# A change to a kernel

A Trainium2 kernel in Tile for eight cores. Each change is traced through the code before it is run; then its result is given, and at the end why.

## The inputs

From the reference program:

~~~python
kernel_name = 'mk_decoder_postln_d1_seqx_r8_cc8c5e'
~~~

The reference program's inputs, by name, type and shape, before any split over the cores:

~~~text
x: bfloat16 [32, 64, 256]
ctx_2048: bfloat16 [32, 64, 256]
L0_attn_w_project: bfloat16 [768, 256]
L0_attn_w_out: bfloat16 [256, 256]
L0_xattn_Wq: bfloat16 [64, 64]
L0_xattn_bq: bfloat16 [64]
L0_xattn_Wk: bfloat16 [64, 64]
L0_xattn_bk: bfloat16 [64]
L0_xattn_Wv: bfloat16 [64, 64]
L0_xattn_bv: bfloat16 [64]
L0_xattn_Wo: bfloat16 [64, 64]
L0_xattn_bo: bfloat16 [64]
L0_ffn_w1: bfloat16 [1024, 256]
L0_ffn_b1: bfloat16 [1024]
L0_ffn_ln_g: bfloat16 [1024]
L0_ffn_ln_b: bfloat16 [1024]
L0_ffn_w2: bfloat16 [256, 1024]
L0_ffn_b2: bfloat16 [256]
~~~

## The kernel

This version passes the check below.

~~~python
import math
import numpy as np
import ml_dtypes
import concourse.bass as bass
import concourse.tile as tile
from concourse import mybir
F32 = mybir.dt.float32
BF = mybir.dt.bfloat16
F16 = mybir.dt.float16
ACT = mybir.ActivationFunctionType
ALU = mybir.AluOpType
AX = mybir.AxisListType
EPS = 1e-5
MAGIC = 1536.0
WMAGIC = 192.0
SH = ("core_a", "core_b", "hbm")
def input_shard_spec():
    return {"x": (SH, None, None), "ctx_2048": (SH, None, None)}
def _consts():
    a = np.zeros((128, 192), np.float32)
    a[:, 0:128] = np.eye(128)
    k = np.arange(128) % 64
    a[:, 128:192] = np.where(k[:, None] > np.arange(64)[None, :], -1e9, 0.0)
    c = np.zeros((128, 512), np.float32)
    kc = 8
    inv = 1.0 / 10000.0 ** (np.arange(0, kc, 2, dtype=np.float32) / kc)
    f = np.arange(256, dtype=np.float32)[:, None] * inv[None, :].astype(np.float32)
    pos = np.concatenate([f, f], axis=-1)
    cos, sin = np.cos(pos).T, np.sin(pos).T
    c[:, 0:256] = np.tile(np.concatenate([cos, sin, cos, sin]), (4, 1))
    c[:, 256:512] = np.tile(np.concatenate([cos, cos, sin, sin]), (4, 1))
    R = np.zeros((8, 8), np.float32)
    for i in range(4):
        R[i, i + 4] = -1.0
        R[i + 4, i] = 1.0
    I8 = np.eye(8, dtype=np.float32)
    e = np.zeros((64, 640), np.float32)
    for h in range(8):
        for blk, (mq, mk) in enumerate([(I8, I8), (R, I8), (I8, R), (R, R)]):
            e[8 * h:8 * h + 8, 32 * h + 8 * blk:32 * h + 8 * blk + 8] = mq.T
            e[8 * h:8 * h + 8, 256 + 32 * h + 8 * blk:256 + 32 * h + 8 * blk + 8] = mk.T
    e[:, 512:576] = np.eye(64)
    e[:, 576:640] = np.eye(64)
    return [v.astype(ml_dtypes.bfloat16) for v in (a, c, e)]
def _constf():
    c = np.zeros((128, 4), np.float32)
    par = (np.arange(128) // 16) % 2
    c[:, 0] = par == 0
    c[:, 1] = par == 1
    c[:, 2] = -0.5
    return c
FLOOR = 1e-5 * math.sqrt(EPS)
def kernel(tc, ins, outs):
    nc = tc.nc
    out = outs[0][:, :, :]
    ins = {k: v[tuple(slice(None) for _ in v.shape)] for k, v in ins.items()}
    V, S, G, PE = nc.vector, nc.scalar, nc.gpsimd, nc.tensor
    ca, cc_, ce = _consts()
    ca_d = nc.inline_tensor(ca, name="kconst_a")
    cc_d = nc.inline_tensor(cc_, name="kconst_c")
    ce_d = nc.inline_tensor(ce, name="kconst_e")
    cf_d = nc.inline_tensor(_constf(), name="kconst_f")
    with tc.sbuf_pool(name="wp", bufs=1) as wp, \
         tc.sbuf_pool(name="work", bufs=2) as wk:
        def sb(name, shape, dt=BF):
            return wp.tile(shape, dt, name=name)
        ring = [0]
        def psS(dt=F32, n=1024, k=None):
            if k is None:
                k = ring[0] % 3
                ring[0] += 1
            return pools[0].tile([128, n], dt, name="psS%d" % k, tag="S%d" % k, bufs=1)
        def psm(shape, dt=F32, tag="M"):
            return pools[0].tile(shape, dt, name="ps" + tag, tag=tag, bufs=1)
        pools = [None]
        xs = sb("xs", [128, 2, 256])
        wpj = sb("wpj", [128, 6, 256])
        wou = sb("wou", [128, 2, 256])
        ca = sb("ca", [128, 192])
        ct = sb("ct", [128, 512])
        ce = sb("ce", [64, 640])
        cf = sb("cf", [128, 4], F32)
        cx = sb("cx", [128, 2, 256])
        wq = sb("wq", [64, 4, 64])
        bi = sb("bi", [64, 4])
        w1 = sb("w1", [128, 8, 256])
        w2 = sb("w2", [128, 2, 1024])
        b1z = sb("b1z", [128, 1024])
        lg = sb("lg", [128, 1024])
        lb = sb("lb", [128, 1024])
        b2 = sb("b2", [128, 256])
        SP = nc.sync
        wpv = ins["L0_attn_w_project"].rearrange("(c p) d -> p c d", p=128)
        SP.dma_start(out=ca[:], in_=ca_d[:, :])
        S.dma_start(out=wpj[:, 0:4], in_=wpv[:, 0:4])
        SP.dma_start(out=xs[:], in_=ins["x"].flatten_outer_dims().rearrange("(p q) d -> q p d", q=128))
        S.dma_start(out=wpj[:, 4:6], in_=wpv[:, 4:6])
        nc.scalar.preload_act_table_set("natural_log_exp_and_others")
        SP.dma_start(out=cf[:], in_=cf_d[:, :])
        SP.dma_start(out=ce[:], in_=ce_d[:, :])
        SP.dma_start(out=wou[:], in_=ins["L0_attn_w_out"].rearrange("(c p) d -> p c d", p=128))
        SP.dma_start(out=cx[:], in_=ins["ctx_2048"].flatten_outer_dims().rearrange("(p q) d -> q p d", q=128))
        SP.dma_start(out=ct[:], in_=cc_d[:, :])
        SP.dma_start(out=w1[:], in_=ins["L0_ffn_w1"].rearrange("(c p) d -> p c d", p=128))
        SP.dma_start(out=w2[:], in_=ins["L0_ffn_w2"].rearrange("(c p) d -> p c d", p=128))
        for i, n in ((1, "Wk"), (0, "Wq"), (2, "Wv"), (3, "Wo")):
            G.dma_start(out=wq[:, i, :], in_=ins["L0_xattn_" + n])
        with nc.allow_non_contiguous_dma(reason="bias columns"):
            for i, n in ((1, "bk"), (0, "bq"), (2, "bv"), (3, "bo")):
                G.dma_start(out=bi[:, i:i + 1], in_=ins["L0_xattn_" + n].unsqueeze(1))
        ident, maskn = ca[:, 0:128], ca[:, 128:192]
        trq, trk = ct[:, 0:256], ct[:, 256:512]
        eqk = [ce[:, 0:256], ce[:, 256:512]]
        dup64 = ce[:, 512:640]
        mh = cf[:, 2:3]
        vab = sb("vab", [128, 2, 2, 16, 17])
        wxT = sb("wxT", [128, 2, 2, 256])
        wbd = sb("wbd", [128, 2, 128])
        dz = [sb("dz%d" % p, [128, 128]) for p in range(2)]
        vpad = [sb("vpad%d" % p, [128, 2, 2, 1024]) for p in range(2)]
        onesf = sb("onesf", [128, 128], F32)
        wrm = sb("wrm", [128, 512])
        V.memset(wrm[:], 0.0)
        V.memset(vab[:], 0.0)
        for p in range(2):
            V.memset(vab[0:64, p, 0, :, 16:17], 1.0)
            V.memset(vab[64:128, p, 1, :, 16:17], 1.0)
        V.memset(wxT[:], 0.0)
        V.memset(wbd[:], 0.0)
        def vdiag(p, sc, bb, off):
            t = vpad[p][:, sc, bb, :]
            return bass.AP(t.tensor, t.offset + off, [list(t.ap[0]), [136, 8], [1, 8]])
        def vpad_init(p):
            G.memset(vpad[p][:].bitcast(F32), 0.0)
            for sc in range(2):
                for bb in range(2):
                    G.memset(vdiag(p, sc, bb, 64 * (1 - bb)), 1.0)
        vpad_init(0)
        vpad_init(1)
        G.memset(b1z[:].bitcast(F32), 0.0)
        G.memset(onesf[:], 1.0)
        for p in range(2):
            G.memset(dz[p][:], 0.0)
        SP.dma_start(out=b1z[0:1, :], in_=ins["L0_ffn_b1"].unsqueeze(0))
        SP.dma_start(out=lg[:], in_=ins["L0_ffn_ln_g"].partition_broadcast(128))
        SP.dma_start(out=lb[:], in_=ins["L0_ffn_ln_b"].partition_broadcast(128))
        SP.dma_start(out=b2[:], in_=ins["L0_ffn_b2"].partition_broadcast(128))
        xT = [sb("xT%d" % p, [128, 2, 128]) for p in range(2)]
        wpT = sb("wpT", [128, 2, 768])
        woT = sb("woT", [128, 2, 256])
        qT = [[sb("qT%d%d" % (p, e), [128, 2, 128]) for e in range(2)] for p in range(2)]
        kT = [sb("kT%d" % p, [128, 2, 128]) for p in range(2)]
        PT = [sb("PT%d" % p, [128, 4, 4, 64]) for p in range(2)]
        rcs = sb("rcs", [128, 2, 16, 1], F32)
        x1 = [sb("x1_%d" % p, [128, 256]) for p in range(2)]
        sts = {}
        def masks(p):
            sts[p] = [psm([128, 256], tag="B%d" % j) for j in range(4)]
            for j in range(4):
                PE.matmul(sts[p][j][:].rearrange("k (a q) -> k a q", a=4), ident,
                          maskn.unsqueeze(1).to_broadcast([128, 4, 64]), start=True, stop=False, skip_group_check=True)
        def trans4(dst, src):
            for dh in range(2):
                for c in range(2):
                    PE.transpose(dst[:, dh, c * 128:(c + 1) * 128], src[:, c, dh * 128:(dh + 1) * 128], ident)
        def x_trans(p, dst):
            for dh in range(2):
                PE.transpose(dst[:, dh, :], xs[:, p, dh * 128:(dh + 1) * 128], ident)
            V.tensor_copy(xT[p][:], dst)
        def proj(p, o_, b0):
            for c in range(2):
                for dh in range(2):
                    PE.matmul(o_[:, c, :], wpT[:, dh, b0 + c * 128:b0 + (c + 1) * 128], xT[p][:, dh, :], start=dh == 0, stop=dh == 1)
        def proj_v(p, o_):
            for dh in range(2):
                PE.matmul(o_, xT[p][:, dh, :], wpT[:, dh, 512:768], start=dh == 0, stop=dh == 1)
            cp = V.tensor_copy if p == 0 else S.copy
            cp(vab[0:64, p, 0, :, 0:16], o_[0:64].rearrange("q (h c) -> q h c", c=16))
            cp(vab[64:128, p, 1, :, 0:16], o_[64:128].rearrange("q (h c) -> q h c", c=16))
        def scores(p):
            for c in range(2):
                for par in range(2):
                    for bb in range(2):
                        for j in range(4):
                            o = (c * 2 + par) * 64
                            PE.matmul(sts[p][j][64 * bb:64 * bb + 64, o:o + 64],
                                      kT[p][32 * j:32 * j + 32, c, 64 * bb:64 * bb + 64],
                                      qT[p][par][32 * j:32 * j + 32, c, 64 * bb:64 * bb + 64],
                                      start=False, stop=True, skip_group_check=True)
            for j in range(4):
                S.activation(PT[p][:, j].rearrange("k a q -> k (a q)"), sts[p][j][:], ACT.Exp, scale=0.25)
        def layernorm(o, s, nm):
            st6 = wk.tile([128, 6], F32, name=nm + "_st")
            mv = wk.tile([128, 2], F32, name=nm + "_mv")
            ve = wk.tile([128, 1], F32, name=nm + "_ve")
            rs = wk.tile([128, 1], F32, name=nm + "_rs")
            V.bn_stats(st6[:], s)
            V.bn_aggr(mv[:], st6[:])
            V.tensor_scalar(ve[:], mv[:, 1:2], EPS, None, ALU.add)
            G.tensor_tensor(rs[:], ve[:], mh, ALU.pow)
            yield
            V.tensor_scalar(o, s, mv[:, 0:1], rs[:], ALU.subtract, ALU.mult)
            return mv, rs
        def self_tail(p, tags="MMM"):
            o = psm([128, 16, 17], tag=tags[0])
            for h in range(16):
                c, j, par = h // 8, (h % 8) // 2, h % 2
                for bb in range(2):
                    PE.matmul(o[64 * bb:64 * bb + 64, h], PT[p][:, j, c * 2 + par, :], vab[:, p, bb, h], start=True, stop=True)
            yield
            att = wk.tile([128, 16, 16], BF, name="att")
            V.reciprocal(rcs[:, p], o[:, :, 16:17])
            V.tensor_tensor(att[:], o[:, :, 0:16], rcs[:, p].to_broadcast([128, 16, 16]), ALU.mult)
            yield
            af = att[:].rearrange("q h c -> q (h c)")
            t = psm([128, 2, 128], BF, tag=tags[1])
            for dh in range(2):
                PE.transpose(t[:, dh, :], af[:, dh * 128:(dh + 1) * 128], ident)
            aT = wk.tile([128, 2, 128], BF, name="aT")
            V.tensor_copy(aT[:], t[:])
            yield
            t = psm([128, 256], tag=tags[2])
            for dh in range(2):
                PE.matmul(t[:], aT[:, dh, :], woT[:, dh, :], start=dh == 0, stop=dh == 1)
            s1 = wk.tile([128, 256], F32, name="s1")
            V.tensor_tensor(s1[:], t[:], xs[:, p, :], ALU.add)
            yield from layernorm(x1[p][:], s1[:], "ln1")
        bx = sb("bx", [128, 5], F32)
        bvd = sb("bvd", [128, 1])
        KS = [[sb("KS%d%d" % (p, g), [128, 2, 256]) for g in range(2)] for p in range(2)]
        QS = [[sb("QS%d%d" % (p, g), [128, 2, 256]) for g in range(2)] for p in range(2)]
        def cross_wx(i, t):
            for half in range(2):
                PE.matmul(t[64 * half:64 * half + 64, :], wq[:, i, :], eqk[i], start=True, stop=True)
            S.copy(wxT[0:64, i, 0, :], t[0:64, :])
            S.copy(wxT[64:128, i, 1, :], t[64:128, :])
        def cross_wbd(t):
            for i in range(2):
                for half in range(2):
                    PE.matmul(t[64 * half:64 * half + 64, i, :], wq[:, 2 + i, :], ident[0:64, 0:64], start=True, stop=True)
            S.copy(wbd[0:64, :, 0:64], t[0:64])
            S.copy(wbd[64:128, :, 64:128], t[64:128])
        def cross_bias(t):
            for i in range(2):
                for g in range(2):
                    PE.matmul(t[:, 2 * i + g:2 * i + g + 1], eqk[i][:, g * 128:(g + 1) * 128], bi[:, i:i + 1], start=True, stop=True)
            PE.matmul(t[:, 4:5], dup64, bi[:, 2:3], start=True, stop=True)
            S.copy(bx[:, 0:4], t[:, 0:4])
            S.copy(bvd[:], t[:, 4:5])
        def cross_bias_o(t):
            PE.matmul(t[:], wbd[:, 1, :], bvd[:], start=True, stop=False)
            PE.matmul(t[:], dup64, bi[:, 3:4], start=False, stop=True)
            S.copy(bx[:, 4:5], t[:])
        def rope_mm(t, i, g, src):
            for bb in range(2):
                PE.matmul(t[:, bb, :], wxT[:, i, bb, g * 128:(g + 1) * 128], src, start=True, stop=True)
        def ks_stt(p, g, t):
            V.scalar_tensor_tensor(KS[p][g][:], t, bx[:, 2 + g:3 + g], trk.unsqueeze(1).to_broadcast([128, 2, 256]), ALU.add, ALU.mult)
        def ks_evac(p, g, t):
            kb = wk.tile([128, 2, 256], BF, name="kb")
            S.activation(kb[:], t, ACT.Identity, bias=bx[:, 2 + g:3 + g])
            G.tensor_tensor(KS[p][g][:], kb[:], trk.unsqueeze(1).to_broadcast([128, 2, 256]), ALU.mult)
        def qs_evac(p, g, t, bbs=(0, 1)):
            for bb in bbs:
                V.scalar_tensor_tensor(QS[p][g][:, bb, :], t[:, bb, :], bx[:, g:g + 1], trq, ALU.add, ALU.mult)
        def v_mm(p, t):
            for sc in range(2):
                PE.matmul(t[:, sc].rearrange("p b c -> p (b c)"), cx[:, p, sc * 128:(sc + 1) * 128], wbd[:, 0, :], start=True, stop=True)
        def v_evac(p, t):
            for sc in range(2):
                for bb in range(2):
                    V.tensor_copy(vdiag(p, sc, bb, 64 * bb), t[:, sc, bb, :].rearrange("p (h c) -> p h c", c=8))
        isq = 1.0 / math.sqrt(8.0)
        Lden = sb("Lden", [128, 2, 256], F32)
        on = [sb("on%d" % p, [128, 256]) for p in range(2)]
        x2 = [sb("x2_%d" % p, [128, 256]) for p in range(2)]
        def norm_cols(p, bb, cs, acc):
            hi, lo = slice(64 * bb, 64 * bb + 64), slice(64 - 64 * bb, 128 - 64 * bb)
            r = wk.tile([128, 256], F32, name="rden")
            S.activation(Lden[hi, p, cs], acc[lo, bb, cs], ACT.Ln)
            S.activation(r[hi, cs], Lden[hi, p, cs], ACT.Exp, scale=-1.0)
            V.tensor_tensor(on[p][hi, cs], acc[hi, bb, cs], r[hi, cs], ALU.mult)
        accs = {}
        pend = []
        def flush():
            for p, bb, heads, pt, first, last in pend:
                if first:
                    if bb == 0:
                        accs[p] = psm([128, 2, 256], tag="A")
                acc = accs[p]
                for k, h in enumerate(heads):
                    for sc in range(2):
                        PE.matmul(acc[:, bb, :], vpad[p][:, sc, bb, h * 128:(h + 1) * 128], pt[:, k, sc, :],
                                  start=first and k == 0 and sc == 0, stop=last and k == 1 and sc == 1)
                if last:
                    norms.append((p, bb, slice(0, 256), acc))
            pend.clear()
        norms = []
        def run_norms():
            for a_ in norms:
                norm_cols(*a_)
            norms.clear()
        def batch(p, bb, g, mid=None):
            st = [psS().rearrange("s (j c t) -> s j c t", j=2, c=2) for _ in range(2)]
            for sc in range(2):
                for j in range(4):
                    PE.matmul(st[j // 2][:, j % 2, sc, :], KS[p][g][32 * j:32 * j + 32, bb, sc * 128:(sc + 1) * 128],
                              QS[p][g][32 * j:32 * j + 32, bb, :], start=True, stop=True)
            items = []
            for u in range(2):
                pt = wk.tile([128, 2, 2, 256], BF, name="pt", bufs=6)
                S.activation(pt[:], st[u][:], ACT.Exp, scale=isq)
                if u == 0:
                    run_norms()
                h0 = g * 4 + 2 * u
                items.append((p, bb, (h0, h0 + 1), pt, h0 == 0, h0 == 6))
            if mid:
                mid()
            flush()
            pend.extend(items)
        lnst = {}
        def cross_tail(p):
            t = psm([128, 256])
            PE.matmul(t[:], wbd[:, 1, :], on[p][:], start=True, stop=True)
            s2 = wk.tile([128, 256], F32, name="s2")
            V.scalar_tensor_tensor(s2[:], t[:], bx[:, 4:5], x1[p][:], ALU.add, ALU.add)
            lnst[p] = yield from layernorm(x2[p][:], s2[:], "ln2")
        ws = sb("ws", [128, 4], F32)
        mw = sb("mw", [128, 2], F32)
        iw = sb("iw", [128, 2], F32)
        w1T = sb("w1T", [128, 2, 1024])
        w2T = sb("w2T", [128, 8, 256])
        identh = sb("identh", [128, 128], F16)
        wfl = [w1[:].rearrange("p c d -> p (c d)"), w2[:].rearrange("p c d -> p (c d)")]
        wz = [sb("wz%d" % i, [128, 2048]) for i in range(2)]
        def w_abs(i, eng, ks):
            for k in ks:
                aj = wk.tile([128, 1024], BF, name="aj")
                if eng is S:
                    S.activation(aj[:], wfl[i][:, k * 1024:(k + 1) * 1024], ACT.Abs, accum_out=ws[:, 2 * i + k:2 * i + k + 1])
                else:
                    V.tensor_reduce(ws[:, 2 * i + k:2 * i + k + 1], wfl[i][:, k * 1024:(k + 1) * 1024], AX.X, ALU.add, apply_absolute_value=True)
        def w_scale():
            t = psm([128, 4])
            PE.matmul(t[:], onesf[:], ws[:], start=True, stop=True)
            wt = wk.tile([128, 2], F32, name="wt")
            V.tensor_reduce(wt[:], t[:].rearrange("p (i k) -> p i k", k=2), AX.X, ALU.add)
            V.tensor_scalar(mw[:], wt[:], 1.0 / 262144.0, 1e-5, ALU.mult, ALU.max)
            V.reciprocal(iw[:], mw[:])
        def w_quant(i, k):
            ks = slice(k * 1024, (k + 1) * 1024)
            wc = wk.tile([128, 1024], BF, name="wc")
            V.tensor_scalar(wc[:], wfl[i][:, ks], iw[:, i:i + 1], WMAGIC, ALU.mult, ALU.add)
            V.tensor_scalar(wz[i][:, ks], wc[:], WMAGIC - 1.0, WMAGIC + 1.0, ALU.max, ALU.min)
        def w_trans(i, q, tag="M"):
            t = psm([128, 1024], BF, tag=tag)
            for c in range(8):
                if i == 0:
                    src = wz[0][:, c * 256 + q * 128:c * 256 + q * 128 + 128]
                else:
                    ic, dd = q * 4 + c // 2, c % 2
                    src = wz[1][:, dd * 1024 + ic * 128:dd * 1024 + ic * 128 + 128]
                PE.transpose(t[:, c * 128:(c + 1) * 128], src, ident)
            dst = w1T[:, q, :] if i == 0 else w2T[:, q * 4:(q + 1) * 4, :].rearrange("p c d -> p (c d)")
            V.tensor_scalar(dst, t[:], WMAGIC, None, ALU.subtract)
        every = sb("every", [128, 2, 8, 256])
        mine = sb("mine", [128, 2, 256])
        def col(nm):
            return wk.tile([128, 1], F32, name=nm)
        hs = [slice(0, 512), slice(512, 1024)]
        fst = [{}, {}]
        def ffn_quant(p):
            F = fst[p]
            mv, rs = lnst[p]
            ms, rr, am, tq, qs, a, dq, hdq, idq = [col("f%d" % i) for i in range(9)]
            V.tensor_reduce(am[:], x2[p][:], AX.X, ALU.max, apply_absolute_value=True)
            V.tensor_scalar(tq[:], am[:], FLOOR, 1.0 / 127.0, ALU.max, ALU.mult)
            V.reciprocal(qs[:], tq[:])
            xq = wk.tile([128, 256], F16, name="xq")
            V.tensor_scalar(xq[:], x2[p][:], qs[:], MAGIC, ALU.mult, ALU.add)
            V.scalar_tensor_tensor(ms[:], rs[:], mv[:, 1:2], rs[:], ALU.mult, ALU.mult)
            V.tensor_scalar(ms[:], ms[:], EPS, None, ALU.add)
            G.tensor_tensor(rr[:], ms[:], mh, ALU.pow)
            t = psm([128, 2, 128], F16)
            for dh in range(2):
                PE.transpose(t[:, dh, :], xq[:, dh * 128:(dh + 1) * 128], identh[:])
            xqT = wk.tile([128, 2, 128], BF, name="xqT")
            yield
            V.tensor_scalar(xqT[:], t[:], MAGIC, 127.0, ALU.subtract, ALU.min)
            V.tensor_scalar(a[:], am[:], rr[:], 1e-5, ALU.mult, ALU.max)
            V.tensor_scalar(dq[:], a[:], mw[:, 0:1], 1.0 / 127.0, ALU.mult, ALU.mult)
            V.reciprocal(idq[:], dq[:])
            V.tensor_copy(dz[p][:, 0:1], idq[:])
            V.tensor_scalar(hdq[:], dq[:], 0.5, None, ALU.mult)
            t = psm([128, 128], BF)
            PE.transpose(t[:], dz[p][:], ident)
            dzT = wk.tile([128, 128], BF, name="dzT")
            yield
            V.tensor_copy(dzT[:], t[:])
            F.update(xqT=xqT, dzT=dzT, hdq=hdq)
        def ffn_mm1(p):
            F = fst[p]
            u = psS(k=p)
            for h in hs:
                for dh in range(2):
                    PE.matmul(u[:, h], F["xqT"][:, dh, :], w1T[:, dh, h], start=dh == 0, stop=False)
            for h in hs:
                PE.matmul(u[:, h], F["dzT"][:], b1z[:, h], start=False, stop=True)
            F["u"] = u
        def ffn_act(p):
            F = fst[p]
            u, hdq = F["u"], F["hdq"]
            th = wk.tile([128, 1024], F32, name="th")
            sl = wk.tile([128, 1024], F32, name="sl")
            ge = wk.tile([128, 1024], BF, name="ge")
            st = wk.tile([128, 2, 6], F32, name="fst")
            for h in hs:
                S.activation(th[:, h], u[:, h], ACT.Tanh, scale=hdq[:])
            for h in hs:
                yield
                V.scalar_tensor_tensor(sl[:, h], th[:, h], 1.0, u[:, h], ALU.add, ALU.mult)
                S.activation(ge[:, h], sl[:, h], ACT.Gelu, scale=hdq[:])
            for i, h in enumerate(hs):
                yield
                V.bn_stats(st[:, i, :], ge[:, h])
            mv2 = wk.tile([128, 2], F32, name="fmv")
            V.bn_aggr(mv2[:], st[:].rearrange("p a b -> p (a b)"))
            ve, r2, ssq, am2, tq2, qs2, rr2, a2, dq2 = [col("g%d" % i) for i in range(9)]
            V.tensor_scalar(ve[:], mv2[:, 1:2], EPS, None, ALU.add)
            G.tensor_tensor(r2[:], ve[:], mh, ALU.pow)
            x2b = wk.tile([128, 256], BF, name="x2b")
            G.tensor_tensor(x2b[:], x2[p][:], b2[:], ALU.add)
            yield
            z = wk.tile([128, 1024], BF, name="z")
            y = wk.tile([128, 1024], BF, name="y")
            V.scalar_tensor_tensor(z[:], ge[:], mv2[:, 0:1], lg[:], ALU.subtract, ALU.mult)
            yield
            V.scalar_tensor_tensor(y[:], z[:], r2[:], lb[:], ALU.mult, ALU.add)
            sq = wk.tile([128, 1024], BF, name="sq")
            S.activation(sq[:], y[:], ACT.Square, accum_out=ssq[:])
            yield
            V.tensor_reduce(am2[:], y[:], AX.X, ALU.max, apply_absolute_value=True)
            V.tensor_scalar(tq2[:], am2[:], FLOOR, 1.0 / 127.0, ALU.max, ALU.mult)
            V.reciprocal(qs2[:], tq2[:])
            yq = wk.tile([128, 1024], F16, name="yq")
            yqT = wk.tile([128, 1024], BF, name="yqT")
            ts = [psS(F16, 512, k=2), psm([128, 512], F16)]
            for i, h in enumerate(hs):
                V.tensor_scalar(yq[:, h], y[:, h], qs2[:], MAGIC, ALU.mult, ALU.add)
                for c in range(4):
                    cc = slice(i * 512 + c * 128, i * 512 + (c + 1) * 128)
                    PE.transpose(ts[i][:, c * 128:(c + 1) * 128], yq[:, cc], identh[:])
            V.tensor_scalar(ssq[:], ssq[:], 1.0 / 1024.0, EPS, ALU.mult, ALU.add)
            G.tensor_tensor(rr2[:], ssq[:], mh, ALU.pow)
            yield
            o = psm([128, 256], tag="A")
            for i, h in enumerate(hs):
                V.tensor_scalar(yqT[:, h], ts[i][:], MAGIC, 127.0, ALU.subtract, ALU.min)
                for c in range(4 * i, 4 * i + 4):
                    PE.matmul(o[:], yqT[:, c * 128:(c + 1) * 128], w2T[:, c, :], start=c == 0, stop=c == 7)
            V.tensor_scalar(a2[:], am2[:], rr2[:], 1e-5, ALU.mult, ALU.max)
            V.tensor_scalar(dq2[:], a2[:], mw[:, 1:2], 1.0 / 127.0, ALU.mult, ALU.mult)
            yield
            s3 = wk.tile([128, 256], F32, name="s3")
            V.scalar_tensor_tensor(s3[:], o[:], dq2[:], x2b[:], ALU.mult, ALU.add)
            yield from layernorm(mine[:, p, :], s3[:], "ln3")
        def exchange(p):
            with tc.collective(replica_groups=[list(range(8))], shared_outs=[every[:, p]], sems=1) as cc:
                (recv,) = cc.sems
                inc = cc.remote_dma_broadcast_einops(every[:, p], mine[:, p, :], remote_sem=recv, repeat="R p f -> S p R f")
                cc.wait_inc(recv, inc, acquire=[every[:, p]])
            nc.sync.dma_start(out=out.flatten_outer_dims().rearrange("(r p q) d -> p q r d", r=8, p=2)[p], in_=every[:, p])
        def run(gen, n=99):
            for _ in range(n):
                if next(gen, "end") == "end":
                    return
        E = mybir.EngineType
        def warm(n, cols=512, tag="B0"):
            wt_ = psm([128, 512], tag=tag)
            for _ in range(n):
                PE.matmul(wt_[:, 0:cols], wrm[:, 0:128], wrm[:, 0:cols], start=True, stop=True)
        with tc.manual_schedule(engines={E.PE, E.Activation, E.DVE, E.Pool}):
          with tc.psum_pool(name="ps1", bufs=1) as ps1:
            pools[0] = ps1
            T2 = [128, 2, 256]
            warm(5)
            masks(0)
            mt = psm([128, 2, 128], BF, "B4")
            x_trans(0, mt[:])
            tq_ = psm(T2, BF, "B5")
            trans4(tq_, wpj[:, 0:2])
            S.copy(wpT[:, :, 0:256], tq_[:])
            tk_ = psm(T2, BF, "B6")
            trans4(tk_, wpj[:, 2:4])
            V.tensor_copy(wpT[:, :, 256:512], tk_[:])
            q0 = psm([128, 2, 128], tag="B4")
            proj(0, q0, 0)
            S.activation(qT[0][0][:], q0[:], ACT.Copy, scale=cf[:, 0:1])
            tv_ = psm(T2, BF, "B7")
            trans4(tv_, wpj[:, 4:6])
            k0 = psm([128, 2, 128], tag="B5")
            proj(0, k0, 256)
            V.tensor_copy(kT[0][:], k0[:])
            V.tensor_scalar(qT[0][1][:], q0[:], cf[:, 1:2], None, ALU.mult)
            S.copy(wpT[:, :, 512:768], tv_[:])
            xt1 = psm([128, 2, 128], BF, "B6")
            x_trans(1, xt1[:])
            scores(0)
            v0 = psm([128, 256], tag="B7")
            proj_v(0, v0[:])
            q1 = psm([128, 2, 128], tag="B4")
            proj(1, q1, 0)
            k1 = psm([128, 2, 128], tag="B5")
            proj(1, k1, 256)
            V.tensor_scalar(qT[1][1][:], q1[:], cf[:, 1:2], None, ALU.mult)
            to_ = psm(T2, BF, "B6")
            trans4(to_, wou)
            st0 = self_tail(0, ("B7", "B4", "B5"))
            run(st0, 1)
            S.activation(qT[1][0][:], q1[:], ACT.Copy, scale=cf[:, 0:1])
            S.copy(woT[:], to_)
            run(st0, 1)
            V.tensor_copy(kT[1][:], k1[:])
            wx = psm([128, 256], tag="B0")
            cross_wx(1, wx[:])
            wx = psm([128, 256], tag="B1")
            cross_wx(0, wx[:])
            bt = psm([128, 2, 64], tag="B2")
            cross_wbd(bt)
            run(st0, 1)
            cbt = psm([128, 5], tag="B3")
            cross_bias(cbt)
            ks0 = psm(T2, tag="B6")
            rope_mm(ks0, 1, 0, cx[:, 0, :])
            run(st0, 1)
            ks_stt(0, 0, ks0[:])
            ks1 = psm(T2, tag="B7")
            rope_mm(ks1, 1, 1, cx[:, 0, :])
            ks_evac(0, 1, ks1[:])
            masks(1)
            vp0 = psm([128, 2, 2, 64], tag="B4")
            v_mm(0, vp0)
            scores(1)
            ks2 = psm(T2, tag="B5")
            rope_mm(ks2, 1, 0, cx[:, 1, :])
            ks_evac(1, 0, ks2[:])
            run(st0)
            v_evac(0, vp0)
            v1t = psm([128, 256], tag="B4")
            qa = psm(T2, tag="B6")
            rope_mm(qa, 0, 0, x1[0][:])
            qb = psm(T2, tag="B5")
            rope_mm(qb, 0, 1, x1[0][:])
            for bb in range(2):
                qs_evac(0, 0, qa, (bb,))
                qs_evac(0, 1, qb, (bb,))
            ks3 = psm(T2, tag="B7")
            rope_mm(ks3, 1, 1, cx[:, 1, :])
            proj_v(1, v1t[:])
            ks_evac(1, 1, ks3[:])
          with tc.psum_pool(name="ps2", bufs=1, reuse_waits="tile") as ps2:
            pools[0] = ps2
            ring[0] = 0
            st1 = self_tail(1)
            batch(0, 0, 0)
            run(st1, 2)
            batch(0, 0, 1, lambda: run(st1, 1))
            def m2():
                run(st1, 1)
            batch(0, 1, 0, m2)
            vp1 = psm([128, 2, 2, 64])
            v_mm(1, vp1)
            cbo = psm([128, 1])
            run(st1)
            v_evac(1, vp1)
            cross_bias_o(cbo)
            w_abs(0, V, (0, 1))
            def m3(g):
                qa = psm(T2)
                rope_mm(qa, 0, g, x1[1][:])
                qs_evac(1, g, qa)
            batch(0, 1, 1, lambda: m3(0))
            m3(1)
            w_abs(1, V, (0, 1))
            batch(1, 0, 0, w_scale)
            V.tensor_copy(identh[:], ident)
            w_quant(0, 0)
            w_quant(0, 1)
            ct0 = cross_tail(0)
            batch(1, 0, 1, lambda: run(ct0, 1))
            w_trans(0, 0)
            run(ct0)
            batch(1, 1, 0, lambda: w_trans(0, 1))
            fq0 = ffn_quant(0)
            run(fq0, 1)
            w_quant(1, 0)
            w_quant(1, 1)
            batch(1, 1, 1, lambda: run(fq0))
            ffn_mm1(0)
            flush()
            run_norms()
            w_trans(1, 0)
            fa0 = ffn_act(0)
            fa1 = ffn_act(1)
            ct1 = cross_tail(1)
            run(ct1, 1)
            run(fa0, 2)
            run(ct1)
            fq1 = ffn_quant(1)
            run(fq1, 1)
            run(fa0, 1)
            run(fq1)
            ffn_mm1(1)
            w_trans(1, 1)
            run(fa0, 3)
            run(fa1, 2)
            run(fa0, 1)
            run(fa1, 1)
            run(fa0, 2)
            run(fa1, 2)
            run(fa0, 2)
            run(fa1, 1)
            run(fa0)
            exchange(0)
            run(fa1)
            exchange(1)
~~~

## The check

Each version is built for the chip and then run in the instruction-level simulator with its race detector on. The run must end, and the outputs must be finite and agree with the reference within bounds. A version can fail by a data race, a semaphore race, a deadlock, NaN or inf, wrong values, a read of memory that it has not written, or a refusal by the build. The simulator fills memory that was never written with NaN and refuses most reads of bytes that still belong to an earlier tile. Tile gives a tile its slot at its first write; tiles of one tag take their slots in the order in which the code first writes them, while other ready work may be reordered; a deadlock over slots is found when the kernel is built.

## Change 1, to the kernel above

~~~diff
--- before.py
+++ after.py
@@ -250,7 +250,7 @@
         def cross_bias_o(t):
             PE.matmul(t[:], wbd[:, 1, :], bvd[:], start=True, stop=False)
             PE.matmul(t[:], dup64, bi[:, 3:4], start=False, stop=True)
-            S.copy(bx[:, 4:5], t[:])
+            V.tensor_copy(bx[:, 4:5], t[:])
         def rope_mm(t, i, g, src):
             for bb in range(2):
                 PE.matmul(t[:, bb, :], wxT[:, i, bb, g * 128:(g + 1) * 128], src, start=True, stop=True)
@@ -340,18 +340,21 @@
                     S.activation(aj[:], wfl[i][:, k * 1024:(k + 1) * 1024], ACT.Abs, accum_out=ws[:, 2 * i + k:2 * i + k + 1])
                 else:
                     V.tensor_reduce(ws[:, 2 * i + k:2 * i + k + 1], wfl[i][:, k * 1024:(k + 1) * 1024], AX.X, ALU.add, apply_absolute_value=True)
-        def w_scale():
-            t = psm([128, 4])
-            PE.matmul(t[:], onesf[:], ws[:], start=True, stop=True)
-            wt = wk.tile([128, 2], F32, name="wt")
-            V.tensor_reduce(wt[:], t[:].rearrange("p (i k) -> p i k", k=2), AX.X, ALU.add)
-            V.tensor_scalar(mw[:], wt[:], 1.0 / 262144.0, 1e-5, ALU.mult, ALU.max)
-            V.reciprocal(iw[:], mw[:])
-        def w_quant(i, k):
+        def w_scale(i):
+            t = psm([128, 2])
+            PE.matmul(t[:], onesf[:], ws[:, 2 * i:2 * i + 2], start=True, stop=True)
+            wt = wk.tile([128, 1], F32, name="wt")
+            V.tensor_reduce(wt[:], t[:], AX.X, ALU.add)
+            V.tensor_scalar(mw[:, i:i + 1], wt[:], 1.0 / 262144.0, 1e-5, ALU.mult, ALU.max)
+            V.reciprocal(iw[:, i:i + 1], mw[:, i:i + 1])
+        wcs = {}
+        def w_q1(i, k):
             ks = slice(k * 1024, (k + 1) * 1024)
-            wc = wk.tile([128, 1024], BF, name="wc")
-            V.tensor_scalar(wc[:], wfl[i][:, ks], iw[:, i:i + 1], WMAGIC, ALU.mult, ALU.add)
-            V.tensor_scalar(wz[i][:, ks], wc[:], WMAGIC - 1.0, WMAGIC + 1.0, ALU.max, ALU.min)
+            wcs[i, k] = wk.tile([128, 1024], BF, name="wc", bufs=2)
+            G.tensor_scalar(wcs[i, k][:], wfl[i][:, ks], iw[:, i:i + 1], WMAGIC, ALU.mult, ALU.add)
+        def w_q2(i, k):
+            ks = slice(k * 1024, (k + 1) * 1024)
+            V.tensor_scalar(wz[i][:, ks], wcs[i, k][:], WMAGIC - 1.0, WMAGIC + 1.0, ALU.max, ALU.min)
         def w_trans(i, q, tag="M"):
             t = psm([128, 1024], BF, tag=tag)
             for c in range(8):
@@ -433,9 +436,17 @@
             yield
             z = wk.tile([128, 1024], BF, name="z")
             y = wk.tile([128, 1024], BF, name="y")
-            V.scalar_tensor_tensor(z[:], ge[:], mv2[:, 0:1], lg[:], ALU.subtract, ALU.mult)
-            yield
-            V.scalar_tensor_tensor(y[:], z[:], r2[:], lb[:], ALU.mult, ALU.add)
+            if p == 0:
+                nb = col("nb")
+                V.tensor_scalar(nb[:], mv2[:, 0:1], r2[:], -1.0, ALU.mult, ALU.mult)
+                S.activation(z[:], ge[:], ACT.Identity, scale=r2[:], bias=nb[:])
+                yield
+                V.tensor_tensor(z[:], z[:], lg[:], ALU.mult)
+                V.tensor_tensor(y[:], z[:], lb[:], ALU.add)
+            else:
+                V.scalar_tensor_tensor(z[:], ge[:], mv2[:, 0:1], lg[:], ALU.subtract, ALU.mult)
+                yield
+                V.scalar_tensor_tensor(y[:], z[:], r2[:], lb[:], ALU.mult, ALU.add)
             sq = wk.tile([128, 1024], BF, name="sq")
             S.activation(sq[:], y[:], ACT.Square, accum_out=ssq[:])
             yield
@@ -544,9 +555,13 @@
             ks2 = psm(T2, tag="B5")
             rope_mm(ks2, 1, 0, cx[:, 1, :])
             ks_evac(1, 0, ks2[:])
+            ks3 = psm(T2, tag="B7")
+            rope_mm(ks3, 1, 1, cx[:, 1, :])
+            v1t = psm([128, 256], tag="B0")
+            proj_v(1, v1t[:])
+            ks_evac(1, 1, ks3[:])
             run(st0)
             v_evac(0, vp0)
-            v1t = psm([128, 256], tag="B4")
             qa = psm(T2, tag="B6")
             rope_mm(qa, 0, 0, x1[0][:])
             qb = psm(T2, tag="B5")
@@ -554,56 +569,59 @@
             for bb in range(2):
                 qs_evac(0, 0, qa, (bb,))
                 qs_evac(0, 1, qb, (bb,))
-            ks3 = psm(T2, tag="B7")
-            rope_mm(ks3, 1, 1, cx[:, 1, :])
-            proj_v(1, v1t[:])
-            ks_evac(1, 1, ks3[:])
           with tc.psum_pool(name="ps2", bufs=1, reuse_waits="tile") as ps2:
             pools[0] = ps2
             ring[0] = 0
             st1 = self_tail(1)
             batch(0, 0, 0)
             run(st1, 2)
+            w_abs(0, V, (0,))
             batch(0, 0, 1, lambda: run(st1, 1))
-            def m2():
-                run(st1, 1)
-            batch(0, 1, 0, m2)
             vp1 = psm([128, 2, 2, 64])
             v_mm(1, vp1)
+            v_evac(1, vp1)
+            batch(0, 1, 0, lambda: run(st1, 1))
             cbo = psm([128, 1])
+            cross_bias_o(cbo)
+            w_abs(0, V, (1,))
             run(st1)
-            v_evac(1, vp1)
-            cross_bias_o(cbo)
-            w_abs(0, V, (0, 1))
+            V.tensor_copy(identh[:], ident)
             def m3(g):
                 qa = psm(T2)
                 rope_mm(qa, 0, g, x1[1][:])
                 qs_evac(1, g, qa)
-            batch(0, 1, 1, lambda: m3(0))
-            m3(1)
+            batch(0, 1, 1)
+            m3(0)
+            batch(1, 0, 0, lambda: m3(1))
+            w_scale(0)
+            w_q1(0, 0)
+            w_q1(0, 1)
             w_abs(1, V, (0, 1))
-            batch(1, 0, 0, w_scale)
-            V.tensor_copy(identh[:], ident)
-            w_quant(0, 0)
-            w_quant(0, 1)
             ct0 = cross_tail(0)
-            batch(1, 0, 1, lambda: run(ct0, 1))
-            w_trans(0, 0)
+            batch(1, 0, 1)
+            w_q2(0, 0)
+            w_q2(0, 1)
+            run(ct0, 1)
+            batch(1, 1, 0, lambda: w_trans(0, 0))
             run(ct0)
-            batch(1, 1, 0, lambda: w_trans(0, 1))
+            w_trans(0, 1)
+            w_scale(1)
+            w_q1(1, 0)
+            w_q1(1, 1)
             fq0 = ffn_quant(0)
             run(fq0, 1)
-            w_quant(1, 0)
-            w_quant(1, 1)
-            batch(1, 1, 1, lambda: run(fq0))
-            ffn_mm1(0)
+            batch(1, 1, 1)
+            run(fq0)
             flush()
             run_norms()
-            w_trans(1, 0)
+            nc.scalar.preload_act_table_set("gelu_and_others")
+            ffn_mm1(0)
             fa0 = ffn_act(0)
             fa1 = ffn_act(1)
             ct1 = cross_tail(1)
             run(ct1, 1)
+            w_q2(1, 0)
+            w_q2(1, 1)
             run(fa0, 2)
             run(ct1)
             fq1 = ffn_quant(1)
@@ -611,16 +629,21 @@
             run(fa0, 1)
             run(fq1)
             ffn_mm1(1)
+            run(fa0, 2)
+            w_trans(1, 0)
             w_trans(1, 1)
-            run(fa0, 3)
+            run(fa0, 1)
+            run(fa1, 1)
+            run(fa0, 1)
+            run(fa1, 1)
+            run(fa0, 1)
+            run(fa1, 1)
+            run(fa0, 1)
             run(fa1, 2)
             run(fa0, 1)
             run(fa1, 1)
-            run(fa0, 2)
-            run(fa1, 2)
-            run(fa0, 2)
+            run(fa0)
             run(fa1, 1)
-            run(fa0)
             exchange(0)
             run(fa1)
             exchange(1)
~~~

### Trace

1. The hunks in order.
 - `cross_bias_o`: the evacuation to `bx[:, 4:5]` moves from ScalarE to VectorE.
 - `w_scale(i)`: works on one weight, with a `[128, 2]` PSUM tile (tag M), `wt` `[128, 1]`, and column i of `mw` and `iw`.
 - `w_quant` splits into `w_q1` (GpSimd, `wc`, bufs=2, kept in `wcs`) and `w_q2` (VectorE, `wz`).
 - `ffn_act`: for p == 0, `z` is an Identity activation with `nb`, then two `tensor_tensor`.
 - ps1: `ks3` (B7) and `v1t` (now B0, was B4) move before `run(st0)`.
 - ps2: the order of `v_evac(1, ..)`, `w_abs`, `m3`, scales, quantisation, transposes and FFN steps changes, and a preload of `gelu_and_others` is added.

2. `V.tensor_copy(bx[:, 4:5], t[:])`: VectorE reads fp32 PSUM and writes fp32 SBUF, which the Trainium skill's PSUM page allows. The inputs `wbd`, `bvd` and `bi` are written in ps1 or by DMA. The first reader of column 4 is `cross_tail(0)`, which comes later. Closed.

3. Does `w_scale(0)` read unwritten `ws` columns? It reads `ws[:, 0:2]`. Column 0 is written by `w_abs(0, V, (0,))` and column 1 by `w_abs(0, V, (1,))`, both earlier. `w_scale(1)` reads columns 2 and 3, written by `w_abs(1, V, (0, 1))`. The old reduction summed pairs `(i k)`, so the sums are unchanged. `ffn_quant(0)` reads `mw[:, 0:1]` after `w_scale(0)`, and outside `w_scale` `mw[:, 1:2]` is first read in the eighth-to-ninth segment of `fa0`, long after `w_scale(1)`. Closed.

4. Is `G.tensor_scalar(wcs[i, k][:], wfl[i][:, ks], iw[:, i:i + 1], WMAGIC, ...)` legal and equal? All operands are in SBUF, and GpSimd is barred from PSUM. The scalar is fp32 per partition. The output is bf16, where values near 192 have a spacing of 1, so the store does the rounding as before. The Trainium skill says ordinary GpSimd elementwise work computes in fp32; it does not state the rounding of its bf16 store. `ks_evac` already stores bf16 from GpSimd, but that does not test ties. This remains a small doubt over values.

5. Slots of `wc` (2): (0,0) and (0,1) are written, then `w_q2(0, 0)` and `w_q2(0, 1)` read them, and only then come `w_q1(1, 0)` and `w_q1(1, 1)`. The last two are read by `w_q2(1, *)` after `run(ct1, 1)`. At most two are live and no write precedes its reader in code order. `wz[1]` is then read by `w_trans(1, 0)` and `w_trans(1, 1)`, later again. Space: `wc` was already two slots of 2 KiB by the pool's default, and `nb` is tiny.

6. ps1 banks. `masks(1)` takes B0..B3 and `scores(1)` ends with Exp reads of all four on ScalarE. Can `v1t` in B0 block? Its first write is the `proj_v(1, ...)` matmul, after those Exps in code, and they depend only on earlier matmuls. `ks3` in B7 follows `ks1`, read by the `ks_evac(0, 1, ...)` activation earlier. On ScalarE the new order is Exps, `kb` of ks2, two `vab` copies, `kb` of ks3. The third `kb` waits for GpSimd's multiply of ks1, which is earlier in the GpSimd order. `qb` in B5 follows ks2, already evacuated; `qa` in B6 follows ks0, read by `ks_stt`. `vp0` in B4 is evacuated by `v_evac(0, vp0)` and nothing else wants B4. No cycle.

7. Is `vab[:, 1]` complete for `self_tail(1)`? The memset, the ones column and both `S.copy` halves precede `run(st1, 2)`. `PT[1]` comes from `scores(1)`. Closed.

8. ps2 tag M, one slot, walked in order: st1's `o` (read in the second segment); st1's transpose tile (copied to `aT` in the mid call); `vp1` (read by `v_evac(1, vp1)` at once); st1's `woT` product (read into `s1` in the mid of `batch(0, 1, 0)`); `cbo`; `m3(0)`; `m3(1)`; `w_scale(0)`; `cross_tail(0)`; `w_trans(0, 0)`; `w_trans(0, 1)`; `w_scale(1)`; `fq0`'s first tile. That one is held over `batch(1, 1, 1)`, which uses S and A only, and read first in `run(fq0)`. Then `fq0`'s second tile, `cross_tail(1)`, `fq1`'s first, held over `run(fa0, 1)`.

9. What is in that `run(fa0, 1)`? Yields of `ffn_act`: 1 after Tanh, 2 after the first Gelu, 3 after the second, 4 after the first `bn_stats`, 5 after `x2b`, 6 after the new `z`, 7 after Square, 8 after the transposes to `ts`, 9 after the w2 product, 10 inside `layernorm`. `run(fa0, 2)` leaves it at 2 and this run takes it to 3, with no M tile. Next `run(fa0, 2)` reaches 5, then both `w_trans(1, *)`. Then fa0 goes to 6, fa1 1, fa0 7, fa1 2, fa0 8 (takes M and S2), fa1 3, fa0 9 (reads both), fa1 5, fa0 10, fa1 6, fa0 ends, fa1 7. While fa0 holds M, fa1 only moves 2 to 3. After `exchange(0)`, fa1 takes S2, M and A. No blocked slot.

10. Tag A: `accs[1]` is last read in `run_norms()` after the explicit `flush()`; `o` of fa0 follows. Tags S0 and S1: `ffn_mm1(0)` and `ffn_mm1(1)` follow all `batch` Exps. Tag S2 likewise.

11. Data readiness in ps2. `m3(0)` reads `x1[1]` after `run(st1)`. `batch(1, 0, 0, ...)` reads `QS[1][0]` from `m3(0)`; its mid writes `QS[1][1]`, first read by `batch(1, 0, 1)`. `on[0]`'s second half is normalised by `run_norms()` inside `batch(1, 0, 1)`, and `run(ct0, 1)` stands after it. `vpad[1]` is filled by `v_evac(1, vp1)` before `batch(1, 0, 1)` flushes p=1. `identh` is copied before `fq0`. `w1T[:, 0]` and `[:, 1]` precede `ffn_mm1(0)`; `w2T` precedes fa0's ninth segment. `x2[0]` is finished by `run(ct0)` before `fq0`.

12. New `z`: `nb = mean * r2 * -1`, so Identity gives `r2*ge - r2*mean`, and `*lg + lb` is the same normalisation. `r2` comes from GpSimd in segment 4-5, ahead of `nb`. The in-place `z` multiply uses identical ranges, and `tensor_tensor` on bf16 is legal. There is one more bf16 rounding of `z`, small beside the 8-bit quantisation that follows.

13. Preload of `gelu_and_others`: after it ScalarE runs Tanh, Gelu, Identity and Square; the last Ln and Exp are in `run_norms()` before it. Does that set hold Tanh? The Trainium skill's activation page does not list it, but says a back-end pass puts a load before every activation that needs one. A missing member costs time only.

14. Forecast: every moved read has its writer earlier, and the one-slot tags drain in code order. The riskiest new access is `v1t` in B0 straight after the scores of p=1; it closes with `S.activation(PT[p][:, j]..., sts[p][j][:], ACT.Exp, ...)`, which comes earlier on ScalarE. What remains is rounding on GpSimd and the extra bf16 step. A pass is expected.

Verdict before the run: it passes the check (chance of passing: 85 in 100).

### Result

The version passed the check.

## Why change 1 passed

A near version deadlocked:

~~~text
concourse.bass_interp.DeadlockException: Deadlock detected!
Tile psM_826 (needed by I-827, InstMatmult from kernel.py::366) is waiting for a slot of tag 'M' of pool 'ps2' (bufs=1); all of that tag's slots are held by psM_804.
If the tiles on a line above must be live at the same time, raise bufs= for their tag or give some of them another tag.
Core 0, ins I-828, InstMatmult from kernel.py::366 deadlocked waiting for instruction I-827, InstMatmult from kernel.py::366 to start in instruction I-828
Core 0, ins I-829, InstMatmult from kernel.py::366 deadlocked waiting for instruction I-828, InstMatmult from kernel.py::366 to start in instruction I-829
[cut]
~~~

From that version to this one:

~~~diff
--- before.py
+++ after.py
@@ -605,4 +605,5 @@
             batch(1, 1, 0, lambda: w_trans(0, 0))
             run(ct0)
+            w_trans(0, 1)
             w_scale(1)
             w_q1(1, 0)
@@ -610,5 +611,5 @@
             fq0 = ffn_quant(0)
             run(fq0, 1)
-            batch(1, 1, 1, lambda: w_trans(0, 1))
+            batch(1, 1, 1)
             run(fq0)
             flush()
~~~

It holds because tag M in ps2 has one slot and every tile on it gets its last read, in code order, before the next M tile's first write. The order most easily broken is around `fq0`. `run(fq0, 1)` stops at the yield after the transposes into `psm([128, 2, 128], F16)`. The reader, `V.tensor_scalar(xqT[:], t[:], ...)`, sits past that yield and is issued only by `run(fq0)`.

Between the two stands `batch(1, 1, 1)`, which takes only `psS` tiles and flushes into tag A. `w_trans(0, 1)` comes before `w_scale(1)`, so its M tile is already drained.

The near version ran `batch(1, 1, 1, lambda: w_trans(0, 1))` in that gap. There `w_trans` asks for an M tile while `fq0`'s is held. Its PE transposes wait for the slot, while the read that would free it is issued only afterwards. The message names tag `M` of `ps2`, bufs=1, one tile held and a matmult waiting. The waiting matmult is at `kernel.py::366`, which by the line numbers of the diffs is the `PE.transpose` in `w_trans`. The only `w_trans` call that differs between the two versions is `w_trans(0, 1)`, and in code order the M tile still held at that point is `fq0`'s. The deciding rule, a one-slot tag passing on only after its holder is released, comes from the message and the code.

The trace in hindsight. The forecast was right, and step 8 decided it: it places `w_trans(0, 1)` before `fq0`'s first tile and sees that tile held over a batch using "S and A only". Step 9's yield count agrees with the code.



Step 4 left GpSimd's bf16 rounding open; the pass shows only that in the simulator the outputs stayed within the check's bounds, and no chip was run. The extra rounding of `z` in step 12 stayed within the check's bounds.

To carry over. When generator segments are reordered around a one-slot PSUM tag, list for each tile the segment that writes it and the one that last reads it, and check that no call or mid callback between them takes the same tag.
